# A change to a kernel

A Trainium2 kernel in raw Bass. Each change is traced through the code before it is run; then its result is given, and at the end why.

## The inputs

From the reference program:

~~~python
kernel_name = 'mk_vit_tower_postln_d1_tok_img256_r4_0890c2'
~~~

The reference program's inputs, by name, type and shape:

~~~text
x: float32 [128, 64, 64, 64]
L0_tok_ln_q_w: float32 [64]
L0_tok_ln_q_b: float32 [64]
L0_tok_Wq: float32 [64, 64]
L0_tok_ln_kv_w: float32 [64]
L0_tok_ln_kv_b: float32 [64]
L0_tok_Wkv: float32 [128, 64]
L0_tok_proj_w: float32 [64, 64]
L0_tok_proj_b: float32 [64]
L0_attn_w_qkv: float32 [64, 192]
L0_attn_w_proj: float32 [64, 64]
L0_attn_b_proj: float32 [64]
L0_attn_slopes: float32 [8]
L0_ffn_router_w: float32 [8, 64]
L0_ffn_w1: float32 [8, 64, 64]
L0_ffn_b1: float32 [8, 64]
L0_ffn_w2: float32 [8, 64, 64]
L0_ffn_b2: float32 [8, 64]
~~~

## The kernel

This version passes the check below. Parts that the changes do not touch are left out, as marked.

~~~python
from contextlib import ExitStack
import concourse.bass as bass
from concourse import mybir
ALU = mybir.AluOpType
ACT = mybir.ActivationFunctionType
AX = mybir.AxisListType.X
F32 = mybir.dt.float32
F16 = mybir.dt.float16
I32 = mybir.dt.int32
def vit_tower_kernel(nc, x, ln_q_w, ln_q_b, Wq, ln_kv_w, ln_kv_b, Wkv, proj_w, proj_b,
                     w_qkv, w_proj, b_proj, slopes, router_w, w1, b1, w2, b2, out):
    P = 128
    B, C, HH, WW = x.shape
    ST = 4
    N = ST * ST
    PX = HH * WW // 2
    HEADS = slopes.shape[0]
    D = C // HEADS
    E = router_w.shape[0]
    SL = 2 * HEADS
    UNITS = B
    TOK_SCALE = float(C) ** -0.5
    ATT_SCALE = float(D) ** -0.5
    EPS = 1e-5
# ... lines 25 to 29 left out
    def done(i, s, lag, per, plus=0):
# ... lines 31 to 35 left out
    def pairs(i, back, per=1):
# ... lines 37 to 39 left out
    def floor0(n):
        return max(0, n) if isinstance(n, int) else n
    def chain(eng, sem, base):
        n = [0]
        def link(ins):
            n[0] += 1
            ins.then_inc(sem, 1)
            eng.wait_ge(sem, base + n[0])
        return link, n
# ... lines 49 to 59 left out
    with ExitStack() as ctx:
        def sb(name, shape, dt=F32):
            return ctx.enter_context(nc.sbuf_tensor(name, shape, dt))
        def sem(name):
            return ctx.enter_context(nc.semaphore(name))
        ps = ctx.enter_context(nc.psum_tensor("ps", [P, 8, 512], F32))
# ... lines 66 to 71 left out
        ident = sb("ident", [P, P])
        centre2 = sb("centre2", [P, P])
# ... lines 74 to 92 left out
        h1 = sb("h1", [P, UNITS, P])
        with ExitStack() as early:
            def sb1(name, shape, dt=F32):
                return early.enter_context(nc.sbuf_tensor(name, shape, dt))
# ... lines 97 to 211 left out
            def _(sp):
                sp.wait_ge(s_zero, 8)
                todo = [
# ... lines 215 to 231 left out
                for dst, src in todo:
                    sp.dma_start(dst, src).then_inc(ld_w, 16)
                assert len(todo) == LOADS
                def load(i, s):
                    sp.wait_ge(lo_done, done(i, s, 1, 2))
                    for b in range(ST):
                        sp.dma_start(xb[:, b * PX // ST:(b + 1) * PX // ST].rearrange("p (a w) -> p a w", w=WW),
                                     xr[bass.ds(i * P, P), s, :, b, :]).then_inc(x_in[s], 16)
# ... lines 240 to 245 left out
            def _(pe):
# ... lines 247 to 252 left out
                nc.tensor.transpose(ps[:, 1, 2 * P:3 * P], qd_tok[:], ident[:]).then_inc(s_pe0, 1)
                pe.wait_ge(s_dve0, 2)
                def step(i, s):
# ... lines 256 to 258 left out
                    def two_pixels(j):
# ... lines 260 to 270 left out
                        for n in (2 * j, 2 * j + 1):
# ... lines 272 to 279 left out
                            mm = nc.tensor.matmul(cv, l, w_h[:, 0:2 * P], start=False, stop=True)
                        mm.then_inc(grp, 1)
# ... lines 282 to 309 left out
                    def attend(r):
# ... lines 311 to 316 left out
                        for j in range(4 * r, 4 * r + 4):
                            mm = nc.tensor.matmul(B7[:, 0:P], vpad[:, s, j * P:(j + 1) * P],
                                                  sm[:, j * P:(j + 1) * P], start=(j == 0),
                                                  stop=(j == SL - 1 and s == 0))
                        if r == 3:
                            if s == 1:
                                pe.wait_ge(sb_done, pairs(i, -1))
                                pe.wait_ge(qd_done, pairs(i, -1))
                                mm = nc.tensor.matmul(B7[:, 0:P], sblk[:], qdm[:], start=False, stop=True)
                            mm.then_inc(o_done, 1)
                    def aggregated():
                        if there(i, s, 2):
# ... lines 329 to 333 left out
                            nc.tensor.transpose(B6[:, 0:P], aggn[:], ident[:]).then_inc(agT_pe, 1)
# ... lines 335 to 374 left out
            def _(act):
# ... lines 376 to 381 left out
                def step(i, s):
# ... lines 383 to 385 left out
                    def pixels_values(j):
# ... lines 387 to 393 left out
                        for n in range(2):
                            for m in range(2):
                                k = 4 * j + 2 * n + m
                                ins = squares(cvw[:, n, m * C:(m + 1) * C], ssq[:, s, k:k + 1])
                        ins.then_inc(cv_done, 1)
                        nc.scalar.activation(vs[:, s, 2 * j * P:(2 * j + 2) * P].rearrange("p (n c) -> p n c", c=P),
                                             cvw[:, :, P:2 * P], ACT.Copy).then_inc(cv_done, 1)
                    def high(half):
                        if there(i, s, -1):
                            act.wait_ge(x_in[o], 16 * ST * (i + 1 if s == 0 else i + 2))
                            act.wait_ge(grp, done(i, s, 1, NS))
                            at = slice(half * PX // 2, (half + 1) * PX // 2)
                            nc.scalar.activation(xh[:, o, at], xb[:, at], ACT.Copy).then_inc(hi_done, 1)
# ... lines 407 to 409 left out
                    if there(i, s, 3):
# ... lines 411 to 414 left out
                        nc.scalar.activation(qT[:, o, :], B6[:, 0:P], ACT.Copy, scale=ATT_SCALE).then_inc(qk_ev, 1)
                        nc.scalar.activation(kT[:, o, :], B6[:, P:2 * P], ACT.Copy).then_inc(qk_ev, 1)
                    if there(i, s, 5):
                        act.wait_ge(lt_done, done(i, s, 5, 1))
                        for m in range(2):
                            ins = squares(lt[:, m * C:(m + 1) * C], ssq[:, o, 2 * N + m:2 * N + m + 1],
                                          l2[:, m * C:(m + 1) * C])
                        ins.then_inc(ln_sq, 1)
                    pixels_values(1)
                    if there(i, s, 3):
                        act.wait_ge(vk_pe, done(i, s, 3, 1))
                        act.wait_ge(lt_done, done(i, s, 5, 1))
                        nc.scalar.activation(
                            vpad[:, o, :].rearrange("p (j w) -> p j w", w=VW)[:, :, 0:D],
                            B6[:, 0:P].rearrange("p (j d) -> p j d", d=D), ACT.Copy).then_inc(vk_ev, 1)
                        if s == 1:
                            act.wait_ge(s_pe, pairs(i, -1))
                            act.wait_ge(kd_done, pairs(i, -1))
                            nc.scalar.activation(vpl[:], B6[:, 0:P], ACT.Copy).then_inc(st_ev, 1)
                            nc.scalar.activation(kpl[:], B6[:, P:2 * P], ACT.Copy).then_inc(st_ev, 1)
                        nc.scalar.activation(htok[:, o, :], B6[:, 2 * P:3 * P], ACT.Copy).then_inc(vk_ev, 1)
                    pixels_values(2)
                    if there(i, s, -1):
# ... lines 438 to 440 left out
                        for m in range(2):
                            ins = squares(B6[:, P + m * C:P + (m + 1) * C],
                                          ssq[:, o, 2 * N + 2 + m:2 * N + 3 + m])
                        ins.then_inc(qp_ev, 1)
                        nc.scalar.activation(h1[:, bass.ds(2 * i + s + 1, 1), :], red[:].unsqueeze(1),
                                             ACT.Copy, scale=1.0 / N).then_inc(rcp_done, 1)
# ... lines 447 to 458 left out
                    if there(i, s, 4):
                        act.wait_ge(o_done, done(i, s, 4, 1))
                        act.wait_ge(pr_done, done(i, s, 5, 1))
                        nc.scalar.activation(oT[:], B7[:, 0:P], ACT.Copy).then_inc(oT_done, 1)
# ... lines 463 to 465 left out
            def _(pool):
# ... lines 467 to 482 left out
                def step(i, s):
                    o = 1 - s
                    if there(i, s, -1):
                        link, n = chain(pool, xs_ch, done(i, s, 0, 3))
                        pool.wait_ge(x_in[o], 16 * ST * (i + 1 if s == 0 else i + 2))
                        pool.wait_ge(xs_done, done(i, s, 0, 1))
                        link(nc.gpsimd.tensor_tensor(xt[:], xb[:, 0:PX // 2], xb[:, PX // 2:PX], ALU.add))
                        link(nc.gpsimd.tensor_tensor(xt[:, 0:PX // 4], xt[:, 0:PX // 4], xt[:, PX // 4:PX // 2],
                                                     ALU.add))
                        xp = xt[:, 0:PX // 4].rearrange("p (k d) -> p d k", d=ST)
                        link(nc.gpsimd.tensor_tensor(xp[:, 0:2, :], xp[:, 0:2, :], xp[:, 2:4, :], ALU.add))
                        pool.wait_ge(qp_pe, done(i, s, 0, 1))
                        pool.wait_ge(rcp_done, done(i, s, 0, 1))
                        nc.gpsimd.tensor_tensor(red[:], xp[:, 0, :], xp[:, 1, :], ALU.add).then_inc(xs_done, 1)
                        pool.wait_ge(hi_done, done(i, s, -1, 2))
                        at = slice(PX // 2, PX)
                        nc.gpsimd.tensor_tensor(xl[:, o, at], xb[:, at], xh[:, o, at],
                                                ALU.subtract).then_inc(lo_done, 1)
                    if there(i, s, 3):
                        pool.wait_ge(qk_ev, done(i, s, 3, 2))
                        pool.wait_ge(sc_done, done(i, s, 5, 4))
                        nc.gpsimd.tensor_tensor(
                            qm[:, o, :].rearrange("p (j c) -> p j c", c=P),
                            qT[:, o, :].unsqueeze(1).to_broadcast([P, SL, P]),
                            headmask[:].unsqueeze(2).to_broadcast([P, SL, P]), ALU.mult).then_inc(qm_done, 1)
                        pool.wait_ge(vk_ev, done(i, s, 3, 2))
                        nc.gpsimd.tensor_tensor(htok[:, o, :], htok[:, o, :], bp_row[:],
                                                ALU.add).then_inc(hb_done, 1)
                    if there(i, s, 1):
                        pool.wait_ge(aw_done, done(i, s, 1, 1))
                        pool.wait_ge(agg_done, done(i, s, 2, 1))
                        nc.gpsimd.tensor_tensor(
                            pv[:].rearrange("p (k d) -> p k d", d=D),
                            vs[:, o, :].rearrange("p (k d) -> p k d", d=D),
                            aw[:].unsqueeze(2).to_broadcast([P, N * SL, D]), ALU.mult).then_inc(pv_done, 1)
                units(pool, step)
            @block.vector
            def _(dve):
# ... lines 521 to 556 left out
                V.tensor_scalar(centre2[:], w_ckv[:, 0:P], 2.0, None, ALU.mult).then_inc(s_dve0, 1)
                dve.wait_ge(s_pe0, 1)
                for j, dst in ((0, w_qc[:, 0:P]), (1, w_ckv[:, 2 * P:3 * P]), (2, w_ckv[:, P:2 * P]), (3, w_pj[:])):
                    link(V.tensor_tensor(dst, ps[:, 0, j * P:(j + 1) * P], blockmask[:], ALU.mult))
                link(V.tensor_scalar(w_qc[:, 0:P], w_qc[:, 0:P], 1.0 / N, None, ALU.mult))
                link(V.tensor_copy(bq_row[:], ps[:, 1, 0:P]))
                link(V.tensor_scalar(bk_row[:], ps[:, 1, P:2 * P], WS, None, ALU.mult))
                link(V.tensor_scalar(w_ckv[:, P:3 * P], w_ckv[:, P:3 * P], WS, None, ALU.mult))
                link(V.tensor_copy(w_h[:], w_ckv[:]))
                link(V.tensor_tensor(w_l[:], w_ckv[:], w_h[:], ALU.subtract))
                link(V.tensor_copy(qdec[:], ps[:, 1, 2 * P:3 * P]))
                V.tensor_tensor(decay[:], decay[:], tril[:].unsqueeze(1).to_broadcast([P, HEADS, P]),
                                ALU.mult).then_inc(s_dve0, 1)
                dve.wait_ge(s_dve0, 2)
                def heads(ap):
                    return ap.rearrange("p (m c) -> p m c", c=C)
                def step(i, s):
                    o = 1 - s
                    def keys(g):
                        if there(i, s, 0):
                            dve.wait_ge(grp, done(i, s, 1, NS, 2 * g + 2))
                            V.tensor_tensor(kq[:, g * GN * P:(g + 1) * GN * P].rearrange("p (n c) -> p n c", c=P),
                                            KB[g % 2].rearrange("p (n c) -> p n c", c=P),
                                            qq[:, s, :].unsqueeze(1).to_broadcast([P, GN, P]),
# ... lines 581 to 592 left out
                    if there(i, s, 1):
                        dve.wait_ge(kq_done, done(i, s, 1, NG))
                        V.tensor_reduce(sc[:], kq[:].rearrange("p (k d) -> p k d", d=D), AX,
                                        ALU.add).then_inc(dred_done, 1)
                    mask(0)
                    if there(i, s, 2):
                        dve.wait_ge(pv_done, done(i, s, 2, 1))
                        V.tensor_reduce(agg[:], pv[:].rearrange("p (n c) -> p c n", c=P), AX,
                                        ALU.add).then_inc(agg_ch, 1)
                    mask(1)
                    if there(i, s, -1):
                        dve.wait_ge(hi_done, done(i, s, -1, 2, -1))
                        at = slice(0, PX // 2)
                        V.tensor_tensor(xl[:, o, at], xb[:, at], xh[:, o, at],
                                        ALU.subtract).then_inc(lo_done, 1)
                    if there(i, s, 2):
                        dve.wait_ge(agg_ch, done(i, s, 2, 1))
                        dve.wait_ge(agT_pe, done(i, s, 3, 1))
                        V.tensor_tensor(aggn[:].rearrange("p (j d) -> p j d", d=D),
                                        agg[:].rearrange("p (j d) -> p j d", d=D),
                                        rden[:].unsqueeze(2).to_broadcast([P, SL, D]), ALU.mult).then_inc(agg_done, 1)
# ... lines 614 to 616 left out
                    link, n = chain(dve, newt_ch, (2 * i + s + 1) * 9)
# ... lines 618 to 620 left out
                    link(V.tensor_scalar(var[:], ssq[:, o, :], 64.0 / 9.0 / C, 64.0 / 9.0 * EPS, ALU.mult, ALU.add))
                    link(V.tensor_scalar(yrs[:].bitcast(I32), var[:].bitcast(I32), -0.5, float(0x5f3759df),
                                         ALU.mult, ALU.add))
                    link(V.tensor_tensor(yt[:], yrs[:], yrs[:], ALU.mult))
                    link(V.tensor_tensor(yt[:], yt[:], var[:], ALU.mult))
                    link(V.scalar_tensor_tensor(yt[:], yt[:], -10.0 / 3.0, yt[:], ALU.add, ALU.mult))
                    link(V.scalar_tensor_tensor(yrs[:], yt[:], 5.0, yrs[:], ALU.add, ALU.mult))
                    link(V.scalar_tensor_tensor(yt[:], yrs[:], -9.0 / 128.0, yrs[:], ALU.mult, ALU.mult))
                    link(V.tensor_tensor(yt[:], yt[:], var[:], ALU.mult))
                    link(V.scalar_tensor_tensor(yrs[:], yt[:], 1.5, yrs[:], ALU.add, ALU.mult))
                    assert n[0] == 9
                    rs_b = yrs[:, 0:2 * N].unsqueeze(2).to_broadcast([P, 2 * N, HEADS])
                    link_q, nq = chain(dve, q_ch, done(i, s, 0, 3))
                    link, n = chain(dve, soft_ch, done(i, s, 2, 5))
                    if there(i, s, 1):
# ... lines 636 to 640 left out
                        link(V.tensor_tensor(sn, sn, sbias[:, o, :].unsqueeze(1).to_broadcast([P, N, SL]), ALU.add))
                        link(V.tensor_reduce(mx[:], sc[:].rearrange("p (n j) -> p j n", j=SL), AX, ALU.max))
                        V.tensor_tensor(sn, sn, mx[:].unsqueeze(1).to_broadcast([P, N, SL]),
                                        ALU.subtract).then_inc(s3_done, 1)
# ... lines 645 to 647 left out
                    if there(i, s, 3) and s == 1:
                        dve.wait_ge(st_ev, pairs(i, 0, 2))
                        dve.wait_ge(s_pe, pairs(i, -1))
                        V.tensor_tensor(kd[:].rearrange("p (m h d) -> p m h d", m=2, d=D),
                                        kpl[:].rearrange("p (m h d) -> p m h d", m=2, d=D),
                                        kdec[:].unsqueeze(1).unsqueeze(3).to_broadcast([P, 2, HEADS, D]),
                                        ALU.mult).then_inc(kd_done, 1)
                    if there(i, s, 5):
                        V.tensor_tensor(h1[:, bass.ds(2 * i + s - 5, 1), :].rearrange("p u (m c) -> p (u m) c", c=C),
                                        heads(lt[:]), yrs[:, 2 * N:2 * N + 2].unsqueeze(2).to_broadcast([P, 2, C]),
                                        ALU.mult).then_inc(h1_done, 1)
                    if there(i, s, -1):
                        link_q(V.tensor_tensor(heads(q2[:]), heads(qps[:]),
                                               yrs[:, 2 * N + 2:2 * N + 4].unsqueeze(2).to_broadcast([P, 2, C]),
                                               ALU.mult))
                    if there(i, s, 1):
# ... lines 664 to 667 left out
                        link(V.tensor_reduce(den[:], ex[:].rearrange("p (n j) -> p j n", j=SL), AX, ALU.add))
                    if there(i, s, -1):
                        link_q(V.tensor_tensor(qq[:, o, :], q2[:], bq_row[:], ALU.add))
                        link_q(V.tensor_tensor(qc[:], qq[:, o, :], bk_row[:], ALU.mult))
                        assert nq[0] == 3
                        V.tensor_reduce(sbias[:, o, :], qc[:].rearrange("p (j d) -> p j d", d=D), AX,
                                        ALU.add).then_inc(qp_done, 1)
                    if there(i, s, 1):
                        link(V.reciprocal(rden[:], den[:]))
                        assert n[0] == 5
                    if there(i, s, 2):
                        dve.wait_ge(pj_done, done(i, s, 2, 1))
                        dve.wait_ge(vk_pe, done(i, s, 4, 1))
                        dve.wait_ge(rcp_done, done(i, s, 2, 1))
                        V.scalar_tensor_tensor(hT[:, s, :].unsqueeze(1), B6[:, P:2 * P].unsqueeze(1), pb_col[:, 0:1],
                                               h1[:, bass.ds(2 * i + s - 2, 1), :],
                                               ALU.add, ALU.add).then_inc(hT_done, 1)
                    keys(2)
                    keys(3)
                    if there(i, s, 4) and s == 0:
                        dve.wait_ge(s_pe, pairs(i, -1))
                        dve.wait_ge(o_done, done(i, s, 5, 1))
                        V.tensor_tensor(sblk[:].rearrange("p (j d) -> p j d", d=D),
                                        B6[:, 3 * P:4 * P].rearrange("p (j d) -> p j d", d=D),
                                        headmask[:].unsqueeze(2).to_broadcast([P, SL, D]),
                                        ALU.mult).then_inc(sb_done, 1)
                    if there(i, s, 4):
                        dve.wait_ge(pr_done, done(i, s, 4, 1))
                        dve.wait_ge(h1_done, done(i, s, 5, 1))
                        dve.wait_ge(hb_done, done(i, s, 4, 1))
# ... lines 698 to 727 stand in the diff
            st_a = sem("st_a")
            tr_a = sem("tr_a")
            tv_a = sem("tv_a")
            lg_pe = sem("lg_pe")
            lg_done = sem("lg_done")
            rt_ch = sem("rt_ch")
            rt_sub = sem("rt_sub")
# ... lines 735 to 755 stand in the diff
                for i in (0, 1):
                    step(i, 0)
                    step(i, 1)
                with eng.Fori(2, G // 2 - 1) as i:
                    step(i, 0)
                    step(i, 1)
                step(G // 2 - 1, 0)
# ... lines 763 to 787 stand in the diff
                    sp.wait_ge(y_done, gdone(i, s, 0, 1))
                    for a in range(2):
                        for c in range(2):
                            k = 2 * a + c
                            sp.dma_start(out[bass.ds(i * 8 + 4 * s + 2 * a, 2), c * P:(c + 1) * P, :].rearrange(
                                "m p d -> p m d"), outb[:, s, k * P:(k + 1) * P].rearrange(
                                "p (m d) -> p m d", m=2)).then_inc(out_done[s], 16)
                with sp.Fori(0, G // 2) as i:
                    store(i, 0)
# ... lines 797 to 802 stand in the diff
                def logits(i, s):
                    o = 1 - s
                    if gthere(i, s, 0):
                        pe.wait_ge(st_a, gdone(i, s, 0, 1))
                        pe.wait_ge(tv_a, gdone(i, s, 2, 1))
                        for k in range(4):
                            mm = nc.tensor.transpose(ps[:, s, k * P:(k + 1) * P], st[:, s, k * P:(k + 1) * P],
                                                     ident[:])
                        mm.then_inc(tr_a, 1)
                    if gthere(i, s, 1):
                        pe.wait_ge(tv_a, gdone(i, s, 1, 1))
                        pe.wait_ge(lg_done, gdone(i, s, 3, 1))
                        for k in range(4):
                            mm = nc.tensor.matmul(ps[:, 2 + o, k * 2 * E:(k + 1) * 2 * E],
# ... lines 817 to 865 stand in the diff
                        act.wait_ge(tr_a, gdone(i, s, 1, 1))
                        nc.scalar.activation(st[:, o, :].rearrange("p (k c) -> p k c", c=P),
                                             h1[:, bass.ds(i * 8 + 4 * s + 4, 4), :], ACT.Copy).then_inc(st_a, 1)
                    if gthere(i, s, 0):
                        act.wait_ge(tr_a, gdone(i, s, 0, 1))
                        act.wait_ge(lg_pe, gdone(i, s, 2, 1))
                        nc.scalar.activation(tokT[:, s, :], ps[:, s, :], ACT.Copy).then_inc(tv_a, 1)
                    if gthere(i, s, 1):
                        act.wait_ge(lg_pe, gdone(i, s, 1, 1))
                        nc.scalar.activation(lg[:, bass.ds(i * 16 + 8 * s - 8, 8), :],
                                             ps[:, 2 + o, 0:8 * E].rearrange("p (t e) -> p t e", e=E),
                                             ACT.Copy).then_inc(lg_done, 1)
                nc.scalar.activation(st[:, 0, :].rearrange("p (k c) -> p k c", c=P), h1[:, 0:4, :],
                                     ACT.Copy).then_inc(st_a, 1)
# ... lines 880 to 922 stand in the diff
                rank_b = rank[:].unsqueeze(1).to_broadcast([P, T, E])
                link(V.tensor_reduce(r1[:], lg[:], AX, ALU.max))
                V.tensor_tensor(lg[:], lg[:], over_e(r1[:]), ALU.subtract).then_inc(rt_sub, 1)
                dve.wait_ge(rt_exp, 1)
                link(V.tensor_reduce(r1[:], lg[:], AX, ALU.add))
                link(V.reciprocal(r2[:], r1[:]))
                link(V.tensor_tensor(lg[:], lg[:], over_e(r2[:]), ALU.mult))
                def first_largest(src, hot):
                    link(V.tensor_reduce(r1[:], src, AX, ALU.max))
                    link(V.tensor_tensor(hot, src, over_e(r1[:]), ALU.is_equal))
                    link(V.tensor_tensor(hot, hot, rank_b, ALU.mult))
                    link(V.tensor_reduce(r2[:], hot, AX, ALU.max))
                    link(V.tensor_tensor(hot, hot, over_e(r2[:]), ALU.is_equal))
                first_largest(lg[:], ra[:])
                link(V.scalar_tensor_tensor(comb[:], ra[:], -2.0, lg[:], ALU.mult, ALU.add))
                first_largest(comb[:], rb[:])
                link(V.tensor_tensor(ra[:], ra[:], rb[:], ALU.add))
                link(V.tensor_tensor(lg[:], lg[:], ra[:], ALU.mult))
# ... lines 941 to 993 stand in the diff
        'L0_ffn_router_w', 'L0_ffn_w1', 'L0_ffn_b1', 'L0_ffn_w2', 'L0_ffn_b2']
_OUTS = [((128, 256, 64), 'float32')]
def kernel(**inputs):
    import numpy as _np
    import concourse.bacc as _bacc
    from concourse import mybir as _mybir
    from concourse.bass_utils import run_bass_kernel_spmd as _run
    nc = _bacc.Bacc("TRN2", target_bir_lowering=False, num_devices=1)
    arrays, args = {}, []
    for name in _INS:
        a = _np.ascontiguousarray(inputs[name])
        arrays[f"in_{name}_dram"] = a
        args.append(nc.dram_tensor(f"in_{name}_dram", a.shape, _mybir.dt.from_np(a.dtype), kind="ExternalInput").ap())
    for i, (shape, dtype) in enumerate(_OUTS):
        dt = _mybir.dt.from_np(_np.dtype(dtype))
        args.append(nc.dram_tensor(f"out_{i}_dram", shape, dt, kind="ExternalOutput").ap())
# ... lines 1010 to 1012 left out
~~~

## The check

Each version is built for the chip and then run in the instruction-level simulator with its race detector on. The run must end, and the outputs must be finite and agree with the reference within bounds. A version can fail by a data race, a semaphore race, a deadlock, NaN or inf, wrong values, a read of memory that it has not written, or a refusal by the build. The simulator fills memory that was never written with NaN and refuses most reads of bytes that still belong to an earlier tile. The race detector takes semaphore waits and drains, with what follows from them, as order. Queue order serves between TensorE's matmuls and transposes, except in the row-tile case below; on another engine it does not order a compute instruction's write after an earlier compute instruction's read, whatever the distance. It also counts as data races, when nothing orders them, two engines on one PSUM bank and 32-partition quadrant, reads included; two matmuls from different row tiles of one tiling mode into one bank and quadrant; and two Pool instructions in which different Q7 cores both read or both write the same 16 partitions, the cores being counted from each operand's start partition. A wait on an engine's compute instruction covers its earlier compute instructions. Most reads of SBUF or PSUM bytes last written under another tensor's name are refused, padding included.

## Change 1, to the kernel above

~~~diff
--- before.py
+++ after.py
@@ -698,30 +698,37 @@
                         V.tensor_tensor(lt[:], B7[:, P:2 * P], htok[:, s, :], ALU.add).then_inc(lt_done, 1)
                 units(dve, step)
         G = UNITS // 4
+        NP = E // 2
         with ExitStack() as late:
             def sb2(name, shape, dt=F32):
                 return late.enter_context(nc.sbuf_tensor(name, shape, dt))
-            w1bd = sb2("w1bd", [P, E, P])
-            w2bd = sb2("w2bd", [P, E, P])
+            w1p = sb2("w1p", [P, NP, P])
+            w2p = sb2("w2p", [P, NP, C])
             rt = sb2("rt", [P, 2 * E])
-            b1c = sb2("b1c", [P, E])
+            b1p = sb2("b1p", [P, NP])
             b2v = sb2("b2v", [P, 4, P])
+            b2h = sb2("b2h", [P, 4, P], F16)
+            b2l = sb2("b2l", [P, 4, P], F16)
+            selj = sb2("selj", [P, 8 * E])
+            sel = sb2("sel", [P, 8 * E, C], F16)
+            ident16 = sb2("ident16", [P, P], F16)
             lg = sb2("lg", [P, 2 * UNITS, E])
             ra = sb2("ra", [P, 2 * UNITS, E])
             rb = sb2("rb", [P, 2 * UNITS, E])
             comb = sb2("comb", [P, 2 * UNITS, E])
+            cmb = sb2("cmb", [P, G, 2, 8 * E], F16)
             r1 = sb2("r1", [P, 2 * UNITS])
             r2 = sb2("r2", [P, 2 * UNITS])
             rank = sb2("rank", [P, E])
             st = sb2("st", [P, 2, 4 * P])
             tokT = sb2("tokT", [P, 2, 4 * P])
-            cb = sb2("cb", [P, 2, P])
-            cbT = sb2("cbT", [P, 2, P])
-            hid = sb2("hid", [P, 2, E, 4 * P])
-            pr = sb2("pr", [P, E, P])
-            y = sb2("y", [P, 4 * P])
+            cbT = sb2("cbT", [P, 2, P], F16)
+            hid = sb2("hid", [P, 4, 2, 4 * P])
+            yT = sb2("yT", [P, 4 * P])
+            y = sb2("y", [P, 2, 4 * P])
             y2 = sb2("y2", [P, 4 * P])
-            nst = sb2("nst", [P, 8, 8])
+            nst = sb2("nst", [P, 4, 8])
+            yrs2 = sb2("yrs2", [P, 2, 8])
             outb = sb2("outb", [P, 2, 4 * P])
             ld2 = sem("ld2")
             z2 = sem("z2")
@@ -735,21 +742,30 @@
             rt_exp = sem("rt_exp")
             comb_done = sem("comb_done")
             st_b = sem("st_b")
-            tr_b = sem("tr_b")
-            tv_b = sem("tv_b")
+            tr_t = sem("tr_t")
+            ev_t = sem("ev_t")
+            tr_c = sem("tr_c")
+            ev_c = sem("ev_c")
             up_done = sem("up_done")
             gelu_done = sem("gelu_done")
+            bc_done = sem("bc_done")
+            hc_done = sem("hc_done")
             dn_done = sem("dn_done")
-            x0_done = sem("x0_done")
-            pr_read = sem("pr_read")
-            x0_read = sem("x0_read")
+            ev_yt = sem("ev_yt")
+            tr_y = sem("tr_y")
+            ev_y = sem("ev_y")
+            sq_done = sem("sq_done")
             y_ch = sem("y_ch")
             y_done = sem("y_done")
             out_done = [sem("out_done0"), sem("out_done1")]
-            def gdone(i, s, lag, per):
+            UB = [ps[:, 0:2, :], ps[:, 2:4, :]]
+            BB = [ps[:, 4, :], ps[:, 5, :]]
+            YB = ps[:, 6, :]
+            TB = ps[:, 7, :]
+            def gdone(i, s, lag, per, plus=0):
                 if isinstance(i, int):
-                    return max(0, min(G, 2 * i + s - lag + 1)) * per
-                return i * (2 * per) + (s - lag + 1) * per
+                    return max(0, max(0, min(G, 2 * i + s - lag + 1)) * per + plus)
+                return i * (2 * per) + (s - lag + 1) * per + plus
             def gthere(i, s, lag):
                 return not isinstance(i, int) or 0 <= 2 * i + s - lag < G
             def groups(eng, step):
@@ -763,25 +779,51 @@
                 step(G // 2 - 1, 1)
                 step(G // 2, 0)
             block2 = late.enter_context(nc.Block())
-            LOADS2 = 16
+            LOADS2 = 8 + 4 * NP + 16
             @block2.gpsimd
             def _(pool):
-                for t in (w1bd, w2bd, rt, b2v, cb):
+                for t in (rt, b2v):
                     nc.gpsimd.memset(t[:], 0.0).then_inc(z2, 1)
                 for e in range(E):
                     nc.gpsimd.memset(rank[:, e:e + 1], float(E - e)).then_inc(z2, 1)
+                def stage(i, s):
+                    pool.wait_ge(tr_t, gdone(i, s, 2, 1))
+                    nc.gpsimd.tensor_copy(st[:, s, :].rearrange("p (k c) -> p k c", c=P),
+                                          h1[:, bass.ds(i * 8 + 4 * s, 4), :]).then_inc(st_b, 1)
+                def step(i, s):
+                    o = 1 - s
+                    if gthere(i, s, -2):
+                        stage(i + 1, s)
+                    if gthere(i, s, 1):
+                        pool.wait_ge(ev_y, gdone(i, s, 1, 1))
+                        pool.wait_ge(y_ch, gdone(i, s, 2, 10, -9))
+                        nc.gpsimd.tensor_tensor(y2[:], y[:, o, :], y[:, o, :], ALU.mult).then_inc(sq_done, 1)
+                        pool.wait_ge(y_ch, gdone(i, s, 1, 10))
+                        pool.wait_ge(out_done[o], 64 * (i - 1 if s == 0 else i))
+                        nc.gpsimd.tensor_tensor(
+                            outb[:, o, :].rearrange("p (t c) -> p t c", c=C),
+                            y[:, o, :].rearrange("p (t c) -> p t c", c=C),
+                            yrs2[:, o, :].unsqueeze(2).to_broadcast([P, 8, C]), ALU.mult).then_inc(y_done, 1)
+                pool.wait_ge(lg_done, G)
+                stage(0, 0)
+                stage(0, 1)
+                groups(pool, step)
             @block2.sync
             def _(sp):
-                sp.wait_ge(z2, 5 + E)
+                sp.wait_ge(z2, 2 + E)
                 todo = []
                 for m in range(2):
                     r = slice(64 * m, 64 * m + 64)
-                    todo += [(w1bd[r, :, r], w1.rearrange("e i o -> i e o")),
-                             (w2bd[r, :, r], w2.rearrange("e i o -> i e o")),
-                             (rt[r, m * E:(m + 1) * E], router_w.rearrange("e c -> c e")),
-                             (b1c[r, :], b1.rearrange("e c -> c e"))]
-                    todo += [(b2v[k * 2 * E + m * E:k * 2 * E + (m + 1) * E, k, r], b2) for k in range(4)]
-                assert len(todo) == LOADS2
+                    for p in range(NP):
+                        todo += [(w1p[r, p, 0:C], w1[2 * p, :, :]), (w1p[r, p, C:P], w1[2 * p + 1, :, :])]
+                        todo += [(w2p[r, p, :], w2[2 * p + m, :, :]),
+                                 (b1p[r, p:p + 1], b1[2 * p + m, :].unsqueeze(1))]
+                    todo += [(rt[r, m * E:(m + 1) * E], router_w.rearrange("e c -> c e"))]
+                    for hl in range(2):
+                        for k in range(4):
+                            at = hl * 64 + k * 2 * E + m * E
+                            todo += [(b2v[at:at + E, k, r], b2)]
+                assert len(todo) == 2 * (4 * NP + 1 + 8)
                 for dst, src in todo:
                     sp.dma_start(dst, src, allow_slow_non_contiguous=True).then_inc(ld2, 16)
                 def store(i, s):
@@ -797,6 +839,7 @@
                     store(i, 1)
                 for s in range(2):
                     sp.wait_ge(out_done[s], G // 2 * 64)
+            LOADS2 = 2 * (4 * NP + 1 + 8)
             @block2.tensor
             def _(pe):
                 pe.wait_ge(ld2, 16 * LOADS2)
@@ -817,49 +860,94 @@
                                                   tokT[:, o, k * P:(k + 1) * P], rt[:], start=True, stop=True)
                         mm.then_inc(lg_pe, 1)
                 groups(pe, logits)
-                def turn(i, s):
-                    pe.wait_ge(st_b, gdone(i, s, 0, 2))
-                    pe.wait_ge(tv_b, gdone(i, s, 1, 2))
+                def turn_tokens(i, s):
+                    pe.wait_ge(st_b, gdone(i, s, 0, 1))
+                    pe.wait_ge(ev_y, gdone(i, s, 3, 1))
                     for k in range(4):
-                        nc.tensor.transpose(ps[:, 0, k * P:(k + 1) * P], st[:, s, k * P:(k + 1) * P], ident[:])
-                    nc.tensor.transpose(ps[:, 1, 0:P], cb[:, s, :], ident[:]).then_inc(tr_b, 1)
+                        mm = nc.tensor.transpose(TB[:, k * P:(k + 1) * P], st[:, s, k * P:(k + 1) * P], ident[:])
+                    mm.then_inc(tr_t, 1)
+                def turn_weights(i, s):
+                    pe.wait_ge(ev_t, gdone(i, s, 0, 1))
+                    nc.tensor.matmul(TB[:, 0:P], cmb[:, bass.ds(2 * i + s, 1), :, :].rearrange(
+                        "p g h j -> p (g h j)"), ident16[:], start=True, stop=True).then_inc(tr_c, 1)
+                def up(i, s, p):
+                    pe.wait_ge(gelu_done, gdone(i, s, 0, NP, p - NP - 1))
+                    if p == 0:
+                        pe.wait_ge(ev_t, gdone(i, s, 0, 1))
+                    for m in range(2):
+                        r = slice(64 * m, 64 * m + 64)
+                        mm = nc.tensor.matmul(UB[p % 2][:, m, :], w1p[r, p, :], tokT[r, s, :], start=True, stop=True)
+                    mm.then_inc(up_done, 1)
+                def spread(i, s, p):
+                    if p == 0:
+                        pe.wait_ge(ev_c, gdone(i, s, 0, 1))
+                    for m in range(2):
+                        pe.wait_ge(hc_done, gdone(i, s, 0, 2 * NP, 2 * p + m - 2 * NP - 1))
+                        for k in range(4):
+                            j = k * 2 * E + m * E + 2 * p
+                            mm = nc.tensor.matmul(BB[m][:, k * P:(k + 1) * P],
+                                                  sel[:, j:j + 2, :].rearrange("p j c -> p (j c)"),
+                                                  cbT[:, s, :], start=True, stop=True)
+                        mm.then_inc(bc_done, 1)
+                def own(i, s):
+                    pe.wait_ge(ev_yt, gdone(i, s, 1, 1))
+                    nc.tensor.matmul(YB, centre2[:], tokT[:, s, :], start=True, stop=False, skip_group_check=True)
+                    for t in (b2h, b2l):
+                        for k in range(4):
+                            nc.tensor.matmul(YB[:, k * P:(k + 1) * P], t[:, k, :], cbT[:, s, :], start=False,
+                                             stop=False, skip_group_check=True)
+                def down(i, s, p):
+                    pe.wait_ge(hc_done, gdone(i, s, 0, 2 * NP, 2 * p + 2 - 2 * NP))
+                    for m in range(2):
+                        r = slice(64 * m, 64 * m + 64)
+                        mm = nc.tensor.matmul(YB[r, :], w2p[:, p, :], hid[:, p, m, :], start=False,
+                                              stop=(p == NP - 1), skip_group_check=True)
+                    mm.then_inc(dn_done, 1)
+                def turn_back(i, s):
+                    pe.wait_ge(ev_c, gdone(i, s, 0, 1, 2) if not isinstance(i, int) else min(G, 2 * i + s + 3))
+                    pe.wait_ge(ev_yt, gdone(i, s, 0, 1))
+                    for k in range(4):
+                        mm = nc.tensor.transpose(TB[:, k * P:(k + 1) * P], yT[:, k * P:(k + 1) * P], ident[:])
+                    mm.then_inc(tr_y, 1)
                 def step(i, s):
-                    o = 1 - s
-                    if isinstance(i, int) and i == 0 and s == 0:
-                        turn(i, s)
-                    for e in range(E):
-                        if e == E - 1 and gthere(i, s, -1):
-                            if s == 0:
-                                turn(i, 1)
-                            else:
-                                turn(i + 1, 0)
-                        if gthere(i, s, 0):
-                            if e == 0:
-                                pe.wait_ge(tv_b, gdone(i, s, 0, 2))
-                            pe.wait_ge(gelu_done, floor0(gdone(i, s, 1, E) + e - 1))
-                            nc.tensor.matmul(ps[:, 2 + e % 2, :], w1bd[:, e, :], tokT[:, s, :], start=True,
-                                             stop=True).then_inc(up_done, 1)
-                        if gthere(i, s, 1):
-                            k, f = e // 2, e % 2
-                            if e == 0:
-                                pe.wait_ge(gelu_done, gdone(i, s, 1, E))
-                            pe.wait_ge(pr_read, floor0(gdone(i, s, 2, 8) + e - 1))
-                            for q in range(4):
-                                mm = nc.tensor.matmul(ps[:, 4 + f, q * P:(q + 1) * P],
-                                                      hid[:, o, 4 * f + q, k * P:(k + 1) * P],
-                                                      w2bd[:, 4 * f + q, :], start=True, stop=True)
-                            mm.then_inc(dn_done, 1)
-                            if f == 1:
-                                pe.wait_ge(x0_read, floor0(gdone(i, s, 2, 4) + k - 1))
-                                nc.tensor.matmul(ps[:, 6 + k % 2, 0:P], cbT[:, o, :], b2v[:, k, :],
-                                                 start=True, stop=False)
-                                nc.tensor.matmul(ps[:, 6 + k % 2, 0:P], tokT[:, o, k * P:(k + 1) * P], centre2[:],
-                                                 start=False, stop=True).then_inc(x0_done, 1)
-                pe.wait_ge(rt_ch, 6)
+                    after = (i, 1) if s == 0 else (i + 1, 0)
+                    before = (i - 1, 1) if s == 0 else (i, 0)
+                    here, prev, more = gthere(i, s, 0), gthere(i, s, 1), gthere(i, s, -1)
+                    if here:
+                        up(i, s, 1)
+                    if more:
+                        turn_tokens(*after)
+                    if here:
+                        spread(i, s, 0)
+                    if prev:
+                        down(*before, NP - 1)
+                    if here:
+                        up(i, s, 2)
+                    if more:
+                        turn_weights(*after)
+                    if here:
+                        spread(i, s, 1)
+                        own(i, s)
+                        down(i, s, 0)
+                        up(i, s, 3)
+                        spread(i, s, 2)
+                    if prev:
+                        turn_back(*before)
+                    if here:
+                        down(i, s, 1)
+                    if more:
+                        up(*after, 0)
+                    if here:
+                        spread(i, s, 3)
+                        down(i, s, 2)
+                pe.wait_ge(rt_ch, 13)
+                pe.wait_ge(comb_done, 2)
+                turn_tokens(0, 0)
+                turn_weights(0, 0)
+                up(0, 0, 0)
                 groups(pe, step)
             @block2.scalar
             def _(act):
-                act.wait_ge(z2, 5 + E)
                 def logits(i, s):
                     o = 1 - s
                     if gthere(i, s, -1):
@@ -880,43 +968,67 @@
                 groups(act, logits)
                 act.wait_ge(rt_sub, 1)
                 nc.scalar.activation(lg[:], lg[:], ACT.Exp).then_inc(rt_exp, 1)
-                def stage(i, s):
-                    act.wait_ge(tr_b, gdone(i, s, 2, 1))
-                    nc.scalar.activation(st[:, s, :].rearrange("p (k c) -> p k c", c=P),
-                                         h1[:, bass.ds(i * 8 + 4 * s, 4), :], ACT.Copy).then_inc(st_b, 1)
-                    nc.scalar.activation(cb[:, s, 0:8 * E].rearrange("p (t e) -> p t e", e=E),
-                                         comb[:, bass.ds(i * 16 + 8 * s, 8), :], ACT.Copy).then_inc(st_b, 1)
-                act.wait_ge(comb_done, 1)
-                stage(0, 0)
+                def tokens(i, s):
+                    act.wait_ge(tr_t, gdone(i, s, 0, 1))
+                    nc.scalar.activation(tokT[:, s, :], TB, ACT.Copy).then_inc(ev_t, 1)
+                def weights(i, s):
+                    act.wait_ge(tr_c, gdone(i, s, 0, 1))
+                    nc.scalar.activation(cbT[:, s, :], TB[:, 0:P], ACT.Copy).then_inc(ev_c, 1)
+                def gelu(i, s, p):
+                    act.wait_ge(up_done, gdone(i, s, 0, NP, p + 1 - NP))
+                    act.wait_ge(dn_done, gdone(i, s, 1, NP, p + 1 - NP))
+                    nc.scalar.activation(hid[:, p, :, :], UB[p % 2], ACT.Gelu,
+                                         bias=b1p[:, p:p + 1]).then_inc(gelu_done, 1)
+                def summed(i, s):
+                    act.wait_ge(dn_done, gdone(i, s, 0, NP))
+                    act.wait_ge(tr_y, gdone(i, s, 1, 1))
+                    nc.scalar.activation(yT[:], YB, ACT.Copy).then_inc(ev_yt, 1)
+                def turned(i, s):
+                    act.wait_ge(tr_y, gdone(i, s, 0, 1))
+                    act.wait_ge(y_done, gdone(i, s, 2, 1))
+                    nc.scalar.activation(y[:, s, :], TB, ACT.Copy).then_inc(ev_y, 1)
                 def step(i, s):
-                    if gthere(i, s, 0):
-                        act.wait_ge(tr_b, gdone(i, s, 0, 1))
-                        act.wait_ge(x0_done, gdone(i, s, 2, 4))
-                        nc.scalar.activation(tokT[:, s, :], ps[:, 0, :], ACT.Copy).then_inc(tv_b, 1)
-                        nc.scalar.activation(cbT[:, s, :], ps[:, 1, 0:P], ACT.Copy).then_inc(tv_b, 1)
-                        act.wait_ge(dn_done, gdone(i, s, 2, 8))
-                        for e in range(E):
-                            if e == E // 2 and gthere(i, s, -1):
-                                if s == 0:
-                                    stage(i, 1)
-                                else:
-                                    stage(i + 1, 0)
-                            act.wait_ge(up_done, floor0(gdone(i, s, 0, E) - E + 1 + e))
-                            nc.scalar.activation(hid[:, s, e, :], ps[:, 2 + e % 2, :], ACT.Gelu,
-                                                 bias=b1c[:, e:e + 1]).then_inc(gelu_done, 1)
+                    after = (i, 1) if s == 0 else (i + 1, 0)
+                    before = (i - 1, 1) if s == 0 else (i, 0)
+                    here, prev, more = gthere(i, s, 0), gthere(i, s, 1), gthere(i, s, -1)
+                    if here:
+                        gelu(i, s, 1)
+                    if more:
+                        tokens(*after)
+                    if prev:
+                        summed(*before)
+                    if here:
+                        gelu(i, s, 2)
+                    if more:
+                        weights(*after)
+                    if here:
+                        gelu(i, s, 3)
+                    if prev:
+                        turned(*before)
+                    if more:
+                        gelu(*after, 0)
+                tokens(0, 0)
+                weights(0, 0)
+                gelu(0, 0, 0)
                 groups(act, step)
             @block2.vector
             def _(dve):
                 V = nc.vector
-                dve.wait_ge(z2, 5 + E)
+                dve.wait_ge(z2, 2 + E)
                 dve.wait_ge(ld2, 16 * LOADS2)
                 T = 2 * UNITS
                 link, n = chain(dve, rt_ch, 0)
-                for t, w in ((w2bd, 2 * E), (b2v, 2 * 4)):
+                for t, w in ((w2p, NP), (b2v, 2 * 4)):
                     th = t[:].rearrange("p e (m c) -> p (e m) c", c=C)
                     link(V.tensor_reduce(r1[:, 0:w], th, AX, ALU.add))
                     link(V.tensor_scalar(r2[:, 0:w], r1[:, 0:w], -1.0 / C, None, ALU.mult))
                     link(V.tensor_tensor(th, th, r2[:, 0:w].unsqueeze(2).to_broadcast([P, w, C]), ALU.add))
+                link(V.memset(r1[:], 0.0))
+                link(V.tensor_copy(b2h[:], b2v[:]))
+                link(V.tensor_tensor(b2l[:], b2v[:], b2h[:], ALU.subtract))
+                link(V.tensor_tensor(selj[:], ident[:, 0:8 * E], ident[:, 8 * E:16 * E], ALU.add))
+                link(V.tensor_copy(ident16[:], ident[:]))
+                link(V.tensor_copy(sel[:], selj[:].unsqueeze(2).to_broadcast([P, 8 * E, C])))
                 dve.wait_ge(lg_done, G)
                 def over_e(ap):
                     return ap.unsqueeze(2).to_broadcast([P, T, E])
@@ -941,53 +1053,43 @@
                 link(V.tensor_reduce(r1[:], lg[:], AX, ALU.add))
                 link(V.tensor_scalar(r1[:], r1[:], 1e-12, None, ALU.max))
                 link(V.reciprocal(r2[:], r1[:]))
-                V.tensor_tensor(comb[:], lg[:], over_e(r2[:]), ALU.mult).then_inc(comb_done, 1)
-                def per_token(ap):
-                    return ap.rearrange("p (t c) -> p t c", c=C)
+                link(V.tensor_tensor(comb[:], lg[:], over_e(r2[:]), ALU.mult))
+                cg = comb[:].rearrange("p (g t) e -> p g (t e)", t=8)
+                V.tensor_copy(cmb[:, :, 0, :], cg).then_inc(comb_done, 1)
+                dve.wait_ge(comb_done, 1)
+                V.tensor_tensor(cmb[:, :, 1, :], cg, cmb[:, :, 0, :], ALU.subtract).then_inc(comb_done, 1)
+                def weighted(i, s, p):
+                    for m in range(2):
+                        if m == 0:
+                            dve.wait_ge(gelu_done, gdone(i, s, 0, NP, p + 1 - NP))
+                        dve.wait_ge(bc_done, gdone(i, s, 0, 2 * NP, 2 * p + m + 1 - 2 * NP))
+                        V.tensor_tensor(hid[:, p, m, :], BB[m], hid[:, p, m, :], ALU.mult).then_inc(hc_done, 1)
                 def step(i, s):
                     o = 1 - s
-                    if not gthere(i, s, 1):
-                        return
-                    YCH = 4 + 2 + 9
-                    link, n = chain(dve, y_ch, gdone(i, s, 2, YCH))
-                    if isinstance(i, int) and i == 0:
-                        dve.wait_ge(comb_done, 1)
-                    for k in range(4):
-                        for f in range(2):
-                            j = 2 * k + f
-                            dve.wait_ge(dn_done, floor0(gdone(i, s, 1, 8) - 7 + j))
-                            wv = comb[:, bass.ds(i * 16 + 8 * s - 8 + 2 * k, 2), 4 * f:4 * f + 4].rearrange(
-                                "p m e -> p e m")
-                            ins = V.tensor_tensor(
-                                pr[:, 4 * f:4 * f + 4, :].rearrange("p e (m c) -> p e m c", c=C),
-                                ps[:, 4 + f, :].rearrange("p (e m c) -> p e m c", e=4, c=C),
-                                wv.unsqueeze(3).to_broadcast([P, 4, 2, C]), ALU.mult)
-                            ins.then_inc(pr_read, 1)
-                        dve.wait_ge(pr_read, floor0(gdone(i, s, 1, 8) - 6 + 2 * k))
-                        link(V.tensor_reduce(y[:, k * P:(k + 1) * P], pr[:].rearrange("p e c -> p c e"), AX, ALU.add))
-                        dve.wait_ge(x0_done, floor0(gdone(i, s, 1, 4) - 3 + k))
-                        ins = V.tensor_tensor(y[:, k * P:(k + 1) * P], ps[:, 6 + k % 2, 0:P],
-                                              y[:, k * P:(k + 1) * P], ALU.add)
-                        ins.then_inc(x0_read, 1)
-                        dve.wait_ge(x0_read, floor0(gdone(i, s, 1, 4) - 3 + k))
-                    v, t, yy = nst[:, 2, :], nst[:, 3, :], nst[:, 4, :]
-                    link(V.tensor_tensor(y2[:], y[:], y[:], ALU.mult))
-                    link(V.tensor_reduce(nst[:, 0, :], per_token(y2[:]), AX, ALU.add))
-                    link(V.tensor_scalar(v, nst[:, 0, :], 64.0 / 9.0 / C, 64.0 / 9.0 * EPS, ALU.mult, ALU.add))
-                    link(V.tensor_scalar(yy.bitcast(I32), v.bitcast(I32), -0.5, float(0x5f3759df), ALU.mult, ALU.add))
-                    link(V.tensor_tensor(t, yy, yy, ALU.mult))
-                    link(V.tensor_tensor(t, t, v, ALU.mult))
-                    link(V.scalar_tensor_tensor(t, t, -10.0 / 3.0, t, ALU.add, ALU.mult))
-                    link(V.scalar_tensor_tensor(yy, t, 5.0, yy, ALU.add, ALU.mult))
-                    link(V.scalar_tensor_tensor(t, yy, -9.0 / 128.0, yy, ALU.mult, ALU.mult))
-                    link(V.tensor_tensor(t, t, v, ALU.mult))
-                    link(V.scalar_tensor_tensor(yy, t, 1.5, yy, ALU.add, ALU.mult))
-                    assert n[0] == YCH, n
-                    dve.wait_ge(out_done[o], 64 * out_before(i, s))
-                    V.tensor_tensor(per_token(outb[:, o, :]), per_token(y[:]),
-                                    yy.unsqueeze(2).to_broadcast([P, 8, C]), ALU.mult).then_inc(y_done, 1)
-                def out_before(i, s):
-                    return i - 1 if s == 0 else i
+                    if gthere(i, s, 0):
+                        weighted(i, s, 0)
+                        weighted(i, s, 1)
+                        weighted(i, s, 2)
+                    if gthere(i, s, 1):
+                        YCH = 10
+                        link, n = chain(dve, y_ch, gdone(i, s, 2, YCH))
+                        dve.wait_ge(sq_done, gdone(i, s, 1, 1))
+                        dve.wait_ge(y_done, gdone(i, s, 3, 1))
+                        a, v, t, yy = nst[:, 0, :], nst[:, 1, :], nst[:, 2, :], yrs2[:, o, :]
+                        link(V.tensor_reduce(a, y2[:].rearrange("p (t c) -> p t c", c=C), AX, ALU.add))
+                        link(V.tensor_scalar(v, a, 64.0 / 9.0 / C, 64.0 / 9.0 * EPS, ALU.mult, ALU.add))
+                        link(V.tensor_scalar(yy.bitcast(I32), v.bitcast(I32), -0.5, float(0x5f3759df), ALU.mult,
+                                             ALU.add))
+                        link(V.tensor_tensor(t, yy, yy, ALU.mult))
+                        link(V.tensor_tensor(t, t, v, ALU.mult))
+                        link(V.scalar_tensor_tensor(t, t, -10.0 / 3.0, t, ALU.add, ALU.mult))
+                        link(V.scalar_tensor_tensor(yy, t, 5.0, yy, ALU.add, ALU.mult))
+                        link(V.scalar_tensor_tensor(t, yy, -9.0 / 128.0, yy, ALU.mult, ALU.mult))
+                        link(V.tensor_tensor(t, t, v, ALU.mult))
+                        link(V.scalar_tensor_tensor(yy, t, 1.5, yy, ALU.add, ALU.mult))
+                        assert n[0] == YCH, n
+                    if gthere(i, s, 0):
+                        weighted(i, s, 3)
                 groups(dve, step)
 _INS = ['x', 'L0_tok_ln_q_w', 'L0_tok_ln_q_b', 'L0_tok_Wq', 'L0_tok_ln_kv_w', 'L0_tok_ln_kv_b', 'L0_tok_Wkv',
         'L0_tok_proj_w', 'L0_tok_proj_b', 'L0_attn_w_qkv', 'L0_attn_w_proj', 'L0_attn_b_proj', 'L0_attn_slopes',
~~~

### Trace

1. Hunks in order.
 - Tensors: block-diagonal `w1bd`/`w2bd` become `w1p`/`w2p`. F16 `b2h`, `b2l`, `sel`, `ident16`, `cmb` are new, and `cbT` becomes F16. `hid`, `y`, `nst` are reshaped, and `yT`, `yrs2` are new.
 - Semaphores: `tr_t`, `ev_t`, `tr_c`, `ev_c`, `bc_done`, `hc_done`, `ev_yt`, `tr_y`, `ev_y`, `sq_done`. Banks: `UB` 0-3, `BB` 4-5, `YB` 6, `TB` 7. `gdone` gains `plus`.
 - Pool: stages `st`, squares `y`, scales into `outb`.
 - Sync: loads renumbered, with `LOADS2` redefined later.
 - PE: `turn_tokens`, `turn_weights`, `up`, `spread`, `own`, `down`, `turn_back`.
 - ACT: `tokens`, `weights`, `gelu`, `summed`, `turned`.
 - DVE: centring of `w2p`, F16 splits, `cmb`, `weighted`, and the norm with 10 links.

2. Sizes. The old slices `4 * f:4 * f + 4` and `e // 2` over four `k` give E = 8, and C = 64 from the output shape. So NP = 4, UNITS = 128, G = 32. `hid` falls from 32 KiB to 16 KiB per partition. `sel` and `cmb` add 8 KiB each, while `w1bd`, `w2bd` and `pr` leave. Growth is small.

3. Load counts. Per `m`: 4*NP = 16, plus 1, plus 8, gives 25, so 50 in all. The first `LOADS2` is 40; is that what PE waits for? `LOADS2 = 2 * (4 * NP + 1 + 8)` = 50 stands before the tensor and vector blocks, and sync uses its own expression. Both waits are for all 50. `z2` receives 2 + E = 10, as awaited. `w1p`, `w2p` and `b1p` are wholly covered by both `m` halves; `rt` and `b2v` are memset first.

4. Setup on DVE. Six links centre, then memset, `b2h`, `b2l`, `selj`, `ident16`, `sel` make 12. PE waits for `rt_ch` 13, which is the first routing reduction, and it arrives. `comb_done` reaches 2 after both halves of `cmb`. ACT's dropped `z2` wait: its read of `b1p` follows `up_done`, which follows PE's `ld2` wait.

5. Layout of the weights. `spread` uses `j = k * 2 * E + m * E + 2 * p`; with token slot t = 2k + m, this is j = t*8 + e. `b2v` uses `hl * 64 + k * 2 * E + m * E`, the same t-major order. Which order does `cmb` hold? The line is `cg = comb[:].rearrange("p (g t) e -> p g (e t)", t=8)`. `comb` is [128, 256, 8], so t has step 8 and count 8, and e has step 1 and count 8. The group (e t) puts e outside with step 1 and t inside with step 8. One [step, count] pair can hold two dimensions only if the outer step is the inner step times its count, here 64; it is 1.

6. Consequence of step 5. An access pattern holds one [step, count] pair per dimension, and `cmb[:, :, 0, :]` is [128, 32, 64]. No pair describes 0, 8, ..., 56, 1, 9, ... . The view has no legal form in three dimensions, so the rearrangement should be refused while the kernel is built. Were it somehow accepted with the named order, row e*8 + t would be read as t*8 + e: token 0, expert 1 would take token 1, expert 0's weight, and outputs would be wrong.

7. PE banks. `up` writes `m` = 0 from rows 0-63 into bank 0 or 2, and `m` = 1 from rows 64-127 into bank 1 or 3. Do two row tiles meet in one bank? No: the bank index `m` separates them. `down` contracts all 128 rows and writes partition halves of bank 6; `own` opens that bank with `start=True` once, and all else uses `start=False`. By the Trainium skill's PSUM page on has_written bits, the later matmuls add.

8. Reuse of bank 7, in step g. `turn_tokens(g+1)` waits for `ev_y` g-1, so group g-2 is turned out. `turn_weights(g+1)` waits for `ev_t` g+2. `turn_back(g-1)` waits for `ev_c` g+2, capped at 32 at the end. All readers are ACT and all are awaited.

9. UB and hid. `up(g,p)` waits for `gelu_done` 4g+p-1, which is the gelu two earlier on that bank pair. `gelu(g,p)` waits for `up_done` 4g+p+1 and `dn_done` 4g+p-3, so down(g-1,p) has read `hid`. For g = 0 the latter clamps to 0.

10. BB. `spread` waits for `hc_done` 8g+2p+m-1, the previous use of bank m; `weighted` waits for `bc_done` 8g+2p+m+1. The DVE writes `hid` in place after `gelu_done`, and `down` waits for 8g+2p+2.

11. Deadlock question for g = 1. PE's down(0,3) needs weighted(0,3), which the DVE issues in step 0. `own(1)` needs summed(0), which needs that down. ACT's `weights(2)` precedes `gelu(1,3)`, and `turn_back(0)` needs only `weights(2)` and summed(0). `up(2,0)` needs gelu(1,2). Every wait points to earlier work. At step(16,0) only the `prev` parts run.

12. Norm. For group g-1, Pool's `y2` write waits for `y_ch` 10(g-2)+1, the earlier reduction; at g = 1 this clamps to 0. `yrs2` reuse waits for `y_done` g-2. `y` reuse in `turned` waits for the store-side product two groups back. `outb` keeps the 64-per-group wait. Ten links are asserted and ten are counted.

13. Pool staging. `stage(i + 1, s)` waits for `tr_t` 2i+s+1, the transpose that read that slot of `st`. The first two stages wait for `lg_done` G, after PE's last reads of the logits phase. The Fori bounds of `groups` are left out.

14. Weighing. The pipeline order holds in every place traced. The fault is the group `(e t)` in `cg`: it names a single dimension that the strides of `comb` cannot give, and it disagrees with the t-major rows that `spread` and `b2v` read. A refusal at build is met first; if the view were built regardless, wrong values would follow. The forecast is a refusal by the build.

Verdict before the run: the build refuses it (chance of passing: 22 in 100).

### Result

The version failed with a data race.

~~~text
PsumBankConflict: PSUM bank conflict (core 0): Activation READ(ps) and the earlier PE WRITE(ps) both use PSUM bank 7, partitions 0-31, and nothing orders them: the earlier instruction is PE instruction #16148 and engine Activation is only synchronized with PE instructions through #16140.
Prior Instruction I-5602 :  PE Matmult out=[dt.float32@ps_set+3968:[[4096, 128], [1, 128]]] in=[dt.float32@ident_set:[[128, 128], [1, 128]], dt.float32@st_set+896:[[1024, 128], [1, 128]]] start_tensor_calc=True stop_tensor_calc=True is_transpose=True tile_size=(128, 128) tile_position=(0, 0)  update:S[tr_t]++1
Current Instruction I-6512 : ACT Activation wait:S[tr_c]>=1 out=[dt.float16@cbT_set:[[256, 128], [1, 128]]] in=[dt.float32@ps_set+3584:[[4096, 128], [1, 128]], 0, 1, 0] func=ActivationFunctionType.Copy  update:S[ev_c]++1
~~~

## Trying a fix

Activation I-6512 is `weights(0, 0)`: `tr_c` >= 1, source offset 3584 = 7*512, bank 7. Prior I-5602, which updates `tr_t`, is the last transpose of `turn_tokens(0, 1)`: `st` offset 896 is slot 1, k = 3. After `turn_weights(0, 0)`, PE issues two `up` calls and four transposes: 2 + 2 + 4 = 8, the gap from #16140 to #16148. Both `up` calls wait for `gelu_done` 0, and the `ev_y` wait is 0, so the added `turn_tokens` may overwrite bank 7 before ACT fills `cbT`. Step 8 took the bank for covered, but later groups are ordered through `gelu_done` or `ev_y`. A repair can hold the write until the preceding group's `ev_c`. A wait inside `turn_tokens` states this before the first transpose at every call; group 0 needs none.

~~~diff
--- before.py
+++ after.py
@@ -864,4 +864,5 @@
                     pe.wait_ge(st_b, gdone(i, s, 0, 1))
                     pe.wait_ge(ev_y, gdone(i, s, 3, 1))
+                    pe.wait_ge(ev_c, gdone(i, s, 1, 1))
                     for k in range(4):
                         mm = nc.tensor.transpose(TB[:, k * P:(k + 1) * P], st[:, s, k * P:(k + 1) * P], ident[:])
~~~

The new count is 0 for group 0 and g for group g, so the `weights` read of the group before precedes each `turn_tokens`. ACT reaches that read without needing the later transpose, so no cycle is added, and the next `ev_c` increment follows that transpose. No space is added. The remaining risk is another startup race or a value error hidden behind this first stop. Chance of passing: 84 in 100.

The patched version passed the check.

The run confirms that the added wait orders the first `weights` read before `turn_tokens(0, 1)`, and no further fault showed; the patched version was not run on a chip. The patch cures the race. It gives up only the overlap of that read with those transposes; for later groups the wait repeats order already there. A wait for `ev_c` 1 in the start-up code, after `up(0, 0, 0)`, would also do.

## Why change 1 failed

The deciding rule is that two engines may not use one PSUM bank and 32-partition quadrant without order between them; it is in the check's text and the Trainium skill's PSUM page. Before the change, `turn` waited for `tv_b`, counted twice per group, so both evacuations of the group before preceded the next transposes. The change split that count into `ev_t` and `ev_c`, and `turn_tokens` took neither. A chip would be harmed: PE can raise `PSUM_COLLISION` or overwrite the weights before ACT reads them.

The trace in hindsight. Step 8 went wrong. It closed bank 7 with "All readers are ACT and all are awaited", yet listed only `ev_y` for `turn_tokens`. Putting the first trip's numbers into `turn_tokens(0, 1)` and `up(0, 0, 1)` would have shown the gap. Step 9 derived 4g+p-1 for `up`, which is 0 at g = 0 and p = 1, but did not carry it to bank 7.

Steps 5 and 6 rest on a misquotation. The printed line is `cg = comb[:].rearrange("p (g t) e -> p g (t e)", t=8)`. There t has step 8 and e step 1 with count 8, so they merge into 64 elements of step 1, in the same t-major order as `spread` and `b2v`. The alleged second fault does not exist: the failing version was built and reached the race detector, and the patched version passed with the line untouched. Step 14 inherits the error, and its sentence that the pipeline order holds in every place traced is false for bank 7.

Two smaller slips did not affect the verdict. Step 2 says "Growth is small", but counting all the tensors that change, the second phase shrinks by about 4 KiB per partition. Step 13 says that the `Fori` bounds of `groups` are left out, but the kernel prints `with eng.Fori(2, G // 2 - 1) as i:`.

To carry over. When several producers share one PSUM bank in a software pipeline, list every reader between two writes and evaluate the next writer's waits for the first group, where clamped counts can fall to 0 and later groups' indirect cover may be absent.
